# A change to a kernel

A Trainium2 kernel in raw Bass. Each change is traced through the code before it is run; then its result is given, and at the end why.

## The inputs

From the reference program:

~~~python
kernel_name = 'mk_adj_resnorm_d2_adj_r2_5c8205'
~~~

The reference program's inputs, by name, type and shape:

~~~text
x: float32 [2048, 256]
adj: int32 [2048, 2048]
nodemask: int32 [2048]
L0_gnn_h_target: float32 [2048, 256]
L0_gnn_ln1_scale: float32 [256]
L0_gnn_ln1_bias: float32 [256]
L0_gnn_Wq: float32 [256, 256]
L0_gnn_bq: float32 [256]
L0_gnn_Wk: float32 [256, 256]
L0_gnn_bk: float32 [256]
L0_gnn_Wv: float32 [256, 256]
L0_gnn_bv: float32 [256]
L0_gnn_Wo: float32 [256, 256]
L0_gnn_bo: float32 [256]
L0_gnn_ln2_scale: float32 [256]
L0_gnn_ln2_bias: float32 [256]
L0_gnn_W1: float32 [256, 1024]
L0_gnn_W2: float32 [1024, 256]
L1_gnn_W_w: float32 [256, 256]
L1_gnn_W_b: float32 [256]
L1_gnn_a: float32 [64, 1]
~~~

## The kernel

This version passes the check below. Parts that the changes do not touch are left out, as marked.

~~~python
import concourse.bass as bass
from concourse import mybir
from contextlib import ExitStack
P = 128
N = 2048
D = 256
H = 8
HD = D // H
NT = N // P
NC = D // P
FF = 4 * D
NF = FF // P
VW = HD + 1
PAIRS = NT // 2
NU = NT * NT
NV = NU + 6
NS = 2 * H
EPS = 1e-5
NEG = -1e30
EMPTY = -1e29
SLOPE = 0.2
AR = 4
def build(nc, ln1_sc, ln1_bc, bqc_d, Wbc, x, h_target, adj_s, nodemask, ln1_s, ln1_b, Wq, Wk, bk, Wv, bv, Wo, bo,
          ln2_s, ln2_b, W1, W2, Ww, WwT, Wb, att_a, out):
    f32, bf16, i32 = mybir.dt.float32, mybir.dt.bfloat16, mybir.dt.int32
    ALU, ACT, AX = mybir.AluOpType, mybir.ActivationFunctionType, mybir.AxisListType
    ds = bass.ds
    with ExitStack() as ctx:
        def sb(name, shape, dt=f32):
            return ctx.enter_context(nc.sbuf_tensor(name, shape, dt))
        def pb(name, shape):
            return ctx.enter_context(nc.psum_tensor(name, shape, f32))
        def sem(name):
            return ctx.enter_context(nc.semaphore(name))
        xs = sb("xs", [P, NT, D])
        ht = sb("ht", [P, NT, D])
        krows = sb("krows", [P, NT, D])
        vrows = sb("vrows", [P, NT, H * VW])
        qT = sb("qT", [P, NT, NC, P])
        macc = sb("macc", [P, NT, H])
        vmean = sb("vmean", [P, D])
        k_dram = [nc.dram_tensor(f"k_dram{l}", (N, D), f32).ap() for l in range(2)]
        v_dram = [nc.dram_tensor(f"v_dram{l}", (N, H * VW), f32).ap() for l in range(2)]
# ... lines 44 to 70 left out
        before = sb("before", [P, P], bf16)
        nhalf = sb("nhalf", [P, 2 * NT])
# ... lines 73 to 83 left out
        stats = sb("stats", [P, 4, 6])
        mv = sb("mv", [P, 2 * NT, 2])
        mv4 = sb("mv4", [P, 4, 2])
        ve = sb("ve", [P, 2 * NT])
        rstd = sb("rstd", [P, 2 * NT])
# ... lines 89 to 122 left out
        ctx = whole
        Oacc = sb("Oacc", [P, NT, H * VW])
        ctx = ExitStack()
        urow = [sb(f"urow{r}", [P, 2], i32) for r in range(2)]
# ... lines 127 to 134 left out
        Z = [sb(f"Z{r}", [P, H * P]) for r in range(2)]
        Y = sb("Y", [P, H * P])
        Pr = [sb(f"Pr{r}", [P, H * P]) for r in range(2)]
        PTs = [sb(f"PTs{r}", [P, H * P]) for r in range(2)]
        mu = sb("mu", [P, H])
        old = [sb(f"old{r}", [P, H]) for r in range(2)]
        dm = [sb(f"dm{r}", [P, H]) for r in range(2)]
        ea = [sb(f"ea{r}", [P, H]) for r in range(2)]
        ctx.close()
        ctx = ExitStack()
        e8 = sb("e8", [P, NT, H])
        w8 = sb("w8", [P, NT, H])
        l8 = sb("l8", [P, NT, H])
        ctxr = sb("ctxr", [P, 2, D])
        tmpr = sb("tmpr", [P, 2, D])
        z = sb("z", [P, 2, D])
        y = sb("y", [P, 2, D])
        yx = sb("yx", [P, 2, D])
        ctxT = sb("ctxT", [P, 2, NC, P])
        yT = sb("yT", [P, NC, 2, P])
        h1 = sb("h1", [P, NF, 2 * P])
        x1s = sb("x1s", [P, 2, D])
        x1T = sb("x1T", [P, 2, NC, P])
        qrow = sb("qrow", [P, 2, D])
        ctx.close()
        ctx = whole
# ... lines 161 to 166 left out
        adj_ld = [sem(f"adj_ld{r}") for r in range(AR)]
        adj_used, consts, dconsts, waug = sem("adj_used"), sem("consts"), sem("dconsts"), sem("waug")
        ve_ready, rstd_ready = sem("ve_ready"), sem("rstd_ready")
        xn_ready, xn_used, ht_done = sem("xn_ready"), sem("xn_used"), sem("ht_done")
        tx_ready, hT_ready, hT_used = sem("tx_ready"), sem("hT_ready"), sem("hT_used")
# ... lines 172 to 179 left out
        carrier = sem("carrier")
        out_done = sem("out_done")
        S = []
        for l in range(2):
            S.append({n: sem(f"{n}_{l}") for n in (
                "k_got0", "k_got1", "v_got0", "v_got1", "m_got0", "m_got1", "q_got0", "q_got1",
                "listed", "vlisted", "mask_ready", "kt_ready", "kt_done", "s_ready", "s_free",
                "y_ready", "z_ready", "exp_done", "ea_done", "pt_ready", "pt_done",
                "pv_done", "merged", "q_clear")})
        M = [{n: sem(f"{n}_m{l}") for n in (
            "w8_ready", "ctx_ready", "ctxT_ready", "ctxT_done", "wo_ready", "ve_ready",
            "rstd_ready", "y_ready", "yT_ready", "yT_done", "h1_ready", "h1_done", "ff_ready",
            "yx_ready", "x1_ready", "x1T_ready", "x1T_done", "h_ready", "h_done",
            "qrT_ready", "qT_done", "neg_ready", "exp_ready", "out_ready")} for l in range(2)]
        block = ctx.enter_context(nc.Block())
        def meet(e, k):
            e.drain().then_inc(phase, 1)
            e.wait_ge(phase, 5 * k)
        def load4(engine, table, p, top):
            return nc.values_load_multi_w_load_instructions(
                table[0:1, ds(p, 1), :].rearrange("o p f -> o (p f)"), engines=[engine], min_val=0,
                max_val=top)[1]
        def wait_alone(e, semaphore, value):
            e.wait_ge(semaphore, value)
            e.sem_inc(carrier, 1)
        def heads(ap, w):
            return ap.rearrange("p (h w) -> p h w", w=w)
        def values(ap):
            return heads(ap, VW)[:, :, 0:HD]
        def store_rows(g, l, j, n):
            g.dma_start(k_dram[l].rearrange("(p a) w -> p a w", a=NT)[:, ds(j, n), :],
                        krows[:, ds(j, n), :]).then_inc(kv_stored[l], 16)
            g.dma_start(v_dram[l].rearrange("(p a) w -> p a w", a=NT)[:, ds(j, n), :],
                        vrows[:, ds(j, n), :]).then_inc(kv_stored[l], 16)
        SMALL = 16 * 15
        def sync_attention(sp, l):
            s = S[l]
            np_ = sp.value_load(npair[0:1, 0:1], min_val=1, max_val=NU // 2)
            def bring(u, r, j):
                sp.wait_ge(s["s_ready"], u + 1)
                for a in range(4):
                    rows = slice(HD * a, HD * a + HD)
                    sp.dma_start(qz[r][rows, a:H:4, :],
                                 qT[rows, ds(j, 1), :, :].rearrange("p o c t -> p (o c) t")
                                 ).then_inc(s[f"q_got{r}"], 16)
            sp.wait_ge(s["q_clear"], 1)
            tiles = load4(mybir.EngineType.SP, tile4, 0, NT - 1)
            bring(0, 0, tiles[2])
            bring(1, 1, tiles[3])
            with sp.Fori(0, np_) as p:
                tiles = load4(mybir.EngineType.SP, tile4, p + 1, NT - 1)
                bring(p * 2 + 2, 0, tiles[2])
                bring(p * 2 + 3, 1, tiles[3])
            for r in range(2):
                wait_alone(sp, s[f"q_got{r}"], (np_ + 1) * 64)
        @block.sync
        def _(sp):
            sp.dma_start(xs[:, :, :], x.rearrange("(p a) d -> p a d", a=NT)).then_inc(ld_x, 16)
            sp.dma_start(ht[:, :, :], h_target.rearrange("(p a) d -> p a d", a=NT)).then_inc(ld_h, 16)
            adj_v = adj_s.rearrange("(p i j) a -> p i (j a)", i=NT, j=NT)
            for r in range(AR):
                sp.dma_start(adjb[r][:, :], adj_v[:, r, :]).then_inc(adj_ld[r], 16)
            with sp.Fori(1, NT // AR) as it:
                for r in range(AR):
                    sp.wait_ge(adj_used, it * AR + (r + 1 - AR))
                    sp.dma_start(adjb[r][:, :], adj_v[:, ds(it * AR + r, 1), :].rearrange(
                        "p i n -> p (i n)")).then_inc(adj_ld[r], 16)
            meet(sp, 1)
            sync_attention(sp, 0)
            meet(sp, 2)
            with sp.Fori(0, PAIRS) as i:
                sp.wait_ge(M[0]["h_done"], i * 2 + 2)
                store_rows(sp, 1, i * 2, 2)
            sp.wait_ge(kv_stored[1], 32 * PAIRS)
            meet(sp, 3)
            sync_attention(sp, 1)
            meet(sp, 4)
            sp.wait_ge(out_done, 16 * NT // 2)
        def pool_attention(g, l):
            s = S[l]
            np_ = g.value_load(npair[0:1, 0:1], min_val=1, max_val=NU // 2)
            def sources(u, r, c):
                wait_alone(g, s["mask_ready"], u + 1)
                wait_alone(g, s["kt_ready"], u + 1)
                g.tensor_copy(urow[r][:, 0:1], srow[:, ds(c, 1)])
                g.tensor_copy(uinv[r][:, :], invalid[:, ds(c, 1)])
                g.tensor_copy(urow[r][:, 1:2], mrow[:, ds(c, 1)]).then_inc(s["listed"], 1)
                wait_alone(g, s["listed"], u + 1)
                g.indirect_dma_start(Mg[r][:, :], None, adj_s,
                                     bass.IndirectOffsetOnAxis(ap=urow[r][:, 1:2], axis=0)
                                     ).then_inc(s[f"m_got{r}"], 16)
                g.indirect_dma_start(Kg[r][:, :], None, k_dram[l],
                                     bass.IndirectOffsetOnAxis(ap=urow[r][:, 0:1], axis=0)
                                     ).then_inc(s[f"k_got{r}"], 16)
            def gather_values(r):
                g.indirect_dma_start(Vg[r][:, :], None, v_dram[l],
                                     bass.IndirectOffsetOnAxis(ap=vrow[r][:, 0:1], axis=0)
                                     ).then_inc(s[f"v_got{r}"], 16)
            def source_values(u, r, c):
                wait_alone(g, s["pv_done"], u + 1)
                g.tensor_copy(vrow[r][:, 0:1], srow[:, ds(c, 1)]).then_inc(s["vlisted"], 1)
                wait_alone(g, s["vlisted"], u + 2)
                gather_values(r)
            for r in range(2):
                last = g.memset(qz[r][:, :, :], 0.0)
            last.then_inc(s["q_clear"], 1)
            g.memset(PTs[1][:, :], 0.0)
            g.memset(vrow[1][:, :], 0).then_inc(s["vlisted"], 1)
            wait_alone(g, s["vlisted"], 1)
            gather_values(1)
            first = g.value_load(npair[0:1, 3:4], min_val=0, max_val=NU)
            sources(0, 0, first)
            columns = load4(mybir.EngineType.Pool, col4, 0, NU)
            sources(1, 1, columns[0])
            source_values(0, 0, first)
            sources(2, 0, columns[1])
            third = g.value_load(npair[0:1, 1:2], min_val=0, max_val=NU)
            sources(3, 1, third)
            with g.Fori(0, np_) as p:
                columns = load4(mybir.EngineType.Pool, col4, p, NU)
                sources(p * 2 + 4, 0, columns[2])
                source_values(p * 2 + 1, 1, columns[0])
                sources(p * 2 + 5, 1, columns[3])
                source_values(p * 2 + 2, 0, columns[1])
            for n in ("m_got", "k_got"):
                for r in range(2):
                    wait_alone(g, s[f"{n}{r}"], (np_ + 2) * 16)
            for r in range(2):
                wait_alone(g, s[f"v_got{r}"], (np_ + 1) * 16)
        @block.gpsimd
        def _(g):
# ... lines 311 to 327 left out
            g.drain()
            g.affine_select(out=identf[:, :], in_=identf[:, :], compare_op=ALU.not_equal, fill=1.0,
                            base=0, pattern=[[-1, P]], channel_multiplier=1)
            g.affine_select(out=before[:, :], in_=before[:, :], compare_op=ALU.is_ge, fill=0.0,
                            base=-1, pattern=[[1, P]], channel_multiplier=-1)
            g.drain().then_inc(consts, 1)
            g.wait_ge(ve_ready, 1)
            g.tensor_tensor(rstd[:, :], ve[:, :], nhalf[:, :], ALU.pow).then_inc(rstd_ready, 1)
            g.wait_ge(ld_small, SMALL)
            g.drain().then_inc(ht_done, 2)
            g.tensor_tensor(bobc[:, :], bobc[:, :], b1bc[:, :], ALU.add)
            g.drain()
            with g.Fori(0, NT // AR) as it:
                for k in range(AR):
                    j = it * AR + k
                    row = ht[:, ds(j, 1), :].rearrange("p o d -> p (o d)")
                    g.wait_ge(xn_ready, j + 1)
                    g.tensor_tensor(row, xn[k % 2][:, 1, :], s1bc[:, :], ALU.mult)
                    g.drain().then_inc(ht_done, 1)
                    g.tensor_tensor(row, row, bobc[:, :], ALU.add)
                wait_alone(g, kv_done, it * AR + (AR + 2))
                store_rows(g, 0, it * AR, AR)
            g.wait_ge(kv_stored[0], 32 * NT // AR)
            meet(g, 1)
            pool_attention(g, 0)
            meet(g, 2)
            g.memset(krows[:, :, :], 0.0)
            g.memset(qrow[:, :, :], 0.0)
            g.drain()
            g.memset(krows[:, :, 0:D:HD], 1.0)
            g.memset(qrow[:, :, 1:D:HD], 1.0)
            g.drain().then_inc(consts, 1)
            m = M[0]
            def average(i):
                for k in range(2):
                    mine = Oacc[:, ds(i * 2 + k, 1), :].rearrange("p o w -> p (o w)")
                    g.tensor_tensor(heads(ctxr[:, k, :], HD), values(mine),
                                    w8[:, ds(i * 2 + k, 1), :].rearrange("p o h -> p (o h)")
                                    .unsqueeze(2).broadcast_to([P, H, HD]), ALU.mult)
                    g.tensor_tensor(heads(tmpr[:, k, :], HD), heads(vmean[:, :], HD),
                                    e8[:, ds(i * 2 + k, 1), :].rearrange("p o h -> p (o h)")
                                    .unsqueeze(2).broadcast_to([P, H, HD]), ALU.mult)
                g.drain()
                g.tensor_tensor(ctxr[:, :, :], ctxr[:, :, :], tmpr[:, :, :], ALU.add
                                ).then_inc(m["ctx_ready"], 1)
            def rsqrt(count):
                g.wait_ge(m["ve_ready"], count)
                g.tensor_tensor(rstd[:, 0:2], ve[:, 0:2], nhalf[:, 0:2], ALU.pow
                                ).then_inc(m["rstd_ready"], 1)
            def residual(i):
                g.wait_ge(m["y_ready"], i + 1)
                g.tensor_tensor(yx[:, :, :], y[:, :, :], xs[:, ds(i * 2, 2), :], ALU.add
                                ).then_inc(m["yx_ready"], 1)
            g.wait_ge(m["w8_ready"], 1)
            average(0)
            rsqrt(1)
            average(1)
            residual(0)
            rsqrt(2)
            with g.Fori(1, PAIRS - 1) as i:
                rsqrt(i * 2 + 1)
                average(i + 1)
                residual(i)
                rsqrt(i * 2 + 2)
            rsqrt(PAIRS * 2 - 1)
            residual(PAIRS - 1)
            rsqrt(PAIRS * 2)
            meet(g, 3)
            pool_attention(g, 1)
            meet(g, 4)
            m = M[1]
            with g.Fori(0, NT // 2) as it:
                g.wait_ge(m["ve_ready"], it + 1)
                g.tensor_tensor(rstd[:, 0:2], ve[:, 0:2], nhalf[:, 0:2], ALU.pow
                                ).then_inc(m["rstd_ready"], 1)
                wait_alone(g, m["out_ready"], it + 1)
                g.dma_start(out.rearrange("(p a) d -> p a d", a=NT)[:, ds(it * 2, 2), :],
                            ht[:, ds(it * 2, 2), :]).then_inc(out_done, 16)
        def bcast(ap):
            return ap.partition_broadcast(P)
        def act_attention(act, l):
            s = S[l]
            np_ = act.value_load(npair[0:1, 0:1], min_val=1, max_val=NU // 2)
            act.drain().then_inc(s["kt_done"], 1)
            act.drain().then_inc(s["exp_done"], 2)
            act.drain().then_inc(s["ea_done"], 1)
            act.drain().then_inc(s["pt_done"], 1)
            act.preload_act_table(ACT.Exp)
            def keys(u, r):
                act.wait_ge(s["kt_ready"], u + 3)
                act.wait_ge(s["s_ready"], u + 1)
                act.activation(KTs[r][:, :], pKT[:, 0:D], ACT.Copy).then_inc(s["kt_done"], 1)
            def slope(u, r):
                act.wait_ge(s["s_ready"], u + 3)
                act.wait_ge(s["s_free"], u + 2)
                act.activation(Y[:, :], pS[r][:, :], ACT.Copy, scale=SLOPE).then_inc(s["y_ready"], 1)
            def weights(u, r):
                act.wait_ge(s["z_ready"], u + 3)
                act.wait_ge(s["pt_ready"], u + 1)
                act.activation(Pr[r][:, :], Z[r][:, :], ACT.Exp).then_inc(s["exp_done"], 1)
                act.activation(ea[r][:, :], dm[r][:, :], ACT.Exp).then_inc(s["ea_done"], 1)
            def transposed(u, r):
                act.wait_ge(s["pt_ready"], u + 3)
                act.wait_ge(s["pv_done"], u + 1)
                act.activation(PTs[r][:, :], pPT[:, :], ACT.Copy).then_inc(s["pt_done"], 1)
            keys(0, 0)
            keys(1, 1)
            if l == 1:
                slope(0, 0)
                slope(1, 1)
            keys(2, 0)
            with act.Fori(0, np_) as p:
                for r in range(2):
                    u = p * 2 + r
                    weights(u, r)
                    if l == 1:
                        slope(u + 2, r)
                    transposed(u, r)
                    keys(u + 3, 1 - r)
        @block.scalar
        def _(act):
            def small(dst, src):
                act.dma_start(dst, src).then_inc(ld_small, 16)
            for c in range(NC):
                rows = slice(P * c, P * c + P)
# ... lines 453 to 479 left out
            with act.Fori(0, NT // 2) as it:
                def scale(j, r):
                    act.wait_ge(tx_ready, j + 1)
                    act.wait_ge(hT_used, j + 1)
                    for i in range(2):
                        for c in range(NC):
                            last = act.activation(
                                hT[r][:, i, c, :], pS[r][:, (2 * i + c) * P:(2 * i + c + 1) * P],
                                ACT.Identity, bias=b1c[:, c:c + 1], scale=s1c[:, c:c + 1])
                    last.then_inc(hT_ready, 1)
                def queries(j, r):
                    act.wait_ge(qp_ready, j + 1)
                    for c in range(NC):
                        last = act.activation(
                            qT[:, ds(j, 1), c, :].rearrange("p o t -> p (o t)"),
                            (pKT, pO)[r][:, c * P:(c + 1) * P],
                            ACT.Identity, bias=bqc[:, c:c + 1], scale=float(HD) ** -0.5)
                    last.then_inc(q_done, 1)
# ... lines 498 to 505 left out
            act.preload_act_table(ACT.Gelu_apprx_tanh)
            def turned(i, src, dst, ready, done):
                act.wait_ge(m[ready], i + 1)
                act.activation(dst, src, ACT.Copy).then_inc(m[done], 1)
            def turned_ctx(i):
                turned(i, pS[0][:, 0:512], ctxT[:, :, :, :].rearrange("p k c t -> p (k c t)"),
                       "ctxT_ready", "ctxT_done")
            def turned_y(i):
                turned(i, pS[1][:, 0:512], yT[:, :, :, :].rearrange("p c k t -> p (c k t)"),
                       "yT_ready", "yT_done")
            def turned_x1(i):
                act.wait_ge(m["x1_ready"], i + 1)
                act.activation(xs[:, ds(i * 2, 2), :], x1s[:, :, :], ACT.Copy)
                turned(i, pKT[:, :], x1T[:, :, :, :].rearrange("p k c t -> p (k c t)"),
                       "x1T_ready", "x1T_done")
            def turned_q(i):
                turned(i, pKT[:, :], qT[:, ds(i * 2, 2), :, :].rearrange("p k c t -> p (k c t)"),
                       "qrT_ready", "qT_done")
            def gelu(i):
                for f in range(NF // 2):
                    act.wait_ge(m["h1_ready"], i * (NF // 2) + (f + 1))
                    act.activation(h1[:, 2 * f:2 * f + 2, :].rearrange("p f t -> p (f t)"),
                                   (pS[1][:, 512:1024], pPT[:, 0:512])[f % 2],
                                   ACT.Gelu_apprx_tanh).then_inc(m["h1_done"], 1)
            act.drain().then_inc(m["qT_done"], 1)
            turned_ctx(0)
            turned_y(0)
            gelu(0)
            turned_ctx(1)
            turned_y(1)
            with act.Fori(1, PAIRS - 1) as i:
                gelu(i)
                turned_x1(i - 1)
                turned_ctx(i + 1)
                turned_y(i + 1)
                turned_q(i - 1)
            gelu(PAIRS - 1)
            turned_x1(PAIRS - 2)
            turned_q(PAIRS - 2)
            turned_x1(PAIRS - 1)
            turned_q(PAIRS - 1)
            meet(act, 3)
            act_attention(act, 1)
            meet(act, 4)
            m = M[1]
            with act.Fori(0, NT // 2) as it:
                act.wait_ge(m["neg_ready"], it + 1)
                act.activation(tmpr[:, :, :], tmpr[:, :, :], ACT.Exp).then_inc(m["exp_ready"], 1)
        def vector_attention(v, l):
            s = S[l]
            np_ = v.value_load(npair[0:1, 0:1], min_val=1, max_val=NU // 2)
            v.memset(macc[:, :, :], NEG)
            v.memset(Oacc[:, :, :], 0.0)
            for r in range(2):
                v.memset(ea[r][:, :], 1.0)
            v.memset(pO[:, 0:H * VW], 0.0)
            v.drain().then_inc(s["mask_ready"], 2)
            v.drain().then_inc(s["s_free"], 2)
            v.drain().then_inc(s["z_ready"], 2)
            def per_tile(a, j):
                return a[:, ds(j, 1), :].rearrange("p o w -> p (o w)")
            def mask(u, r, half):
                v.wait_ge(s[f"m_got{r}"], half * 16 + 16)
                v.wait_ge(s["s_ready"], u + 1)
                v.tensor_scalar(Mb[r][:, :], Mg[r][:, :], 0.0, uinv[r][:, 0:1], ALU.is_equal, ALU.max
                                ).then_inc(s["mask_ready"], 1)
            def leak(u, r):
                v.wait_ge(s["y_ready"], u + 1)
                v.wait_ge(s["exp_done"], u + 1)
                v.tensor_tensor(Z[r][:, :], pS[r][:, :], Y[:, :], ALU.max).then_inc(s["s_free"], 1)
            def add(u, j):
                mine = per_tile(Oacc, j)
                v.wait_ge(s["pv_done"], u + 3)
                v.tensor_tensor(mine, mine, pO[:, 0:H * VW], ALU.add).then_inc(s["merged"], 1)
            def rescale(u, r, j):
                mine = per_tile(Oacc, j)
                v.wait_ge(s["ea_done"], u + 2)
                v.tensor_tensor(heads(mine, VW), heads(mine, VW),
                                ea[r][:, :].unsqueeze(2).broadcast_to([P, H, VW]), ALU.mult)
            def step(u, r, tiles):
# ... lines 586 to 596 left out
                v.tensor_tensor(heads(Z[r][:, :], P), heads(scores[:, :], P),
                                kept.unsqueeze(2).broadcast_to([P, H, P]), ALU.subtract
                                ).then_inc(s["z_ready"], 1)
                add(u - 2, tiles[0])
# ... lines 601 to 604 left out
            if l == 1:
                leak(0, 0)
            with v.Fori(0, np_) as p:
                tiles = load4(mybir.EngineType.DVE, tile4, p, NT - 1)
                for r in range(2):
# ... lines 610 to 615 left out
                v.drain()
                add(np_ * 2 + (r - 2), tiles[r])
        def averaging_weights(v, ready):
            sums = Oacc[:, :, :].rearrange("p j (h w) -> p j h w", w=VW)[:, :, :, HD]
            v.tensor_scalar(e8[:, :, :], macc[:, :, :], EMPTY, None, ALU.is_lt)
            v.drain()
            v.tensor_tensor(l8[:, :, :], e8[:, :, :], sums, ALU.add)
            v.tensor_scalar(w8[:, :, :], e8[:, :, :], -1.0, 1.0, ALU.mult, ALU.add)
            v.drain()
            v.reciprocal(l8[:, :, :], l8[:, :, :])
            v.drain()
            v.tensor_tensor(w8[:, :, :], w8[:, :, :], l8[:, :, :], ALU.mult).then_inc(ready, 1)
        def averages(v, j0, dst):
            for k in range(2):
                j = ds(j0 + k, 1)
                v.tensor_tensor(heads(dst[:, k, :], HD),
                                values(Oacc[:, j, :].rearrange("p o w -> p (o w)")),
                                w8[:, j, :].rearrange("p o h -> p (o h)").unsqueeze(2)
                                .broadcast_to([P, H, HD]), ALU.mult)
                v.tensor_tensor(heads(tmpr[:, k, :], HD), heads(vmean[:, :], HD),
                                e8[:, j, :].rearrange("p o h -> p (o h)").unsqueeze(2)
                                .broadcast_to([P, H, HD]), ALU.mult)
            v.drain()
            v.tensor_tensor(dst[:, :, :], dst[:, :, :], tmpr[:, :, :], ALU.add)
            v.drain()
        def statistics(v, rows, ready):
            v.drain()
            for k in range(2):
                v.bn_stats(stats[:, k, :], rows[:, k, :])
            v.drain()
            for k in range(2):
                v.bn_aggr(mv[:, k, :], stats[:, k, :])
            v.drain()
            v.tensor_scalar(ve[:, 0:2], mv[:, 0:2, 1], EPS, None, ALU.add).then_inc(ready, 1)
        def between(v):
            m = M[0]
            def norm2(i, count):
                v.wait_ge(m["wo_ready"], i + 1)
                v.tensor_tensor(z[:, :, :], pS[0][:, 512:1024].rearrange("p (k d) -> p k d", k=2),
                                ht[:, ds(i * 2, 2), :], ALU.add)
                statistics(v, z, m["ve_ready"])
                v.wait_ge(m["rstd_ready"], count)
                for k in range(2):
                    v.tensor_scalar(y[:, k, :], z[:, k, :], mv[:, k, 0:1], rstd[:, k:k + 1],
                                    ALU.subtract, ALU.mult)
                v.drain()
                for k in range(2):
                    v.scalar_tensor_tensor(y[:, k, :], y[:, k, :], tm[:, ds(i * 2 + k, 1)],
                                           s2bc[:, :], ALU.mult, ALU.mult)
                v.drain()
                for k in range(2):
                    v.scalar_tensor_tensor(y[:, k, :], b2bc[:, :], tm[:, ds(i * 2 + k, 1)],
                                           y[:, k, :], ALU.mult, ALU.add)
                v.drain().then_inc(m["y_ready"], 1)
            def norm3(i, count):
                v.wait_ge(m["yx_ready"], i + 1)
                v.wait_ge(m["ff_ready"], i + 1)
                v.tensor_tensor(z[:, :, :], pPT[:, 512:1024].rearrange("p (k d) -> p k d", k=2),
                                yx[:, :, :], ALU.add)
                statistics(v, z, m["ve_ready"])
                v.wait_ge(m["rstd_ready"], count)
                for k in range(2):
                    v.tensor_scalar(x1s[:, k, :], z[:, k, :], mv[:, k, 0:1], rstd[:, k:k + 1],
                                    ALU.subtract, ALU.mult)
                v.drain().then_inc(m["x1_ready"], 1)
            def values_scores(i):
                for k in range(2):
                    v.wait_ge(m["h_ready"], i * 2 + (k + 1))
                    j, h = i * 2 + k, (pO, pS[1])[k]
                    v.tensor_tensor(values(vrows[:, ds(j, 1), :].rearrange("p o d -> p (o d)")),
                                    heads(h[:, 0:D], HD), heads(bh[:, 0:D], HD), ALU.add)
                    v.tensor_tensor(qrow[:, k, 0:D:HD], h[:, D:D + H], bh[:, D:D + H], ALU.add)
                    v.tensor_tensor(krows[:, ds(j, 1), 1:D:HD].rearrange("p o h -> p (o h)"),
                                    h[:, D + H:D + NS], bh[:, D + H:D + NS], ALU.add)
                    v.drain().then_inc(m["h_done"], 1)
            averaging_weights(v, m["w8_ready"])
            v.wait_ge(ld_late, 16 * 7)
            v.wait_ge(consts, 2)
            norm2(0, 1)
            norm2(1, 2)
            with v.Fori(1, PAIRS - 1) as i:
                norm3(i - 1, i * 2 + 1)
                values_scores(i - 1)
                norm2(i + 1, i * 2 + 2)
            norm3(PAIRS - 2, PAIRS * 2 - 1)
            values_scores(PAIRS - 2)
            norm3(PAIRS - 1, PAIRS * 2)
            values_scores(PAIRS - 1)
            v.wait_ge(vm_ready, 2)
            v.tensor_copy(vmean[:, :], pS[0][:, 0:D])
        def ending(v):
            m = M[1]
            averaging_weights(v, m["w8_ready"])
            v.drain()
            with v.Fori(0, NT // 2) as it:
                j0 = it * 2
                averages(v, j0, ctxr)
                v.tensor_scalar(tmpr[:, :, :], ctxr[:, :, :], 0.0, None, ALU.min
                                ).then_inc(m["neg_ready"], 1)
                v.scalar_tensor_tensor(y[:, :, :].rearrange("p k d -> p (k d)"),
                                       ctxr[:, :, :].rearrange("p k d -> p (k d)"), 0.0,
                                       xs[:, ds(j0, 2), :].rearrange("p k d -> p (k d)"),
                                       ALU.max, ALU.add)
                v.drain()
                v.wait_ge(m["exp_ready"], it + 1)
                v.scalar_tensor_tensor(y[:, :, :].rearrange("p k d -> p (k d)"),
                                       tmpr[:, :, :].rearrange("p k d -> p (k d)"), -1.0,
                                       y[:, :, :].rearrange("p k d -> p (k d)"), ALU.add, ALU.add)
                statistics(v, y, m["ve_ready"])
                v.wait_ge(m["rstd_ready"], it + 1)
                for k in range(2):
                    v.tensor_scalar(ht[:, ds(j0 + k, 1), :].rearrange("p o d -> p (o d)"), y[:, k, :],
                                    mv[:, k, 0:1], rstd[:, k:k + 1], ALU.subtract, ALU.mult)
                v.drain().then_inc(m["out_ready"], 1)
        @block.vector
        def _(v):
            v.wait_ge(ld_x, 16)
            v.wait_ge(ld_h, 16)
            with v.Fori(0, NT // 2) as it:
                for k in range(2):
                    for i, src in enumerate((xs, ht)):
                        v.bn_stats(stats[:, 2 * k + i, :],
                                   src[:, ds(it * 2 + k, 1), :].rearrange("p o d -> p (o d)"))
                v.drain()
                for k in range(4):
                    v.bn_aggr(mv4[:, k, :], stats[:, k, :])
                v.drain()
                v.tensor_copy(mv[:, ds(it * 4, 4), :], mv4[:, :, :])
            v.drain()
            v.tensor_scalar(ve[:, :], mv[:, :, 1], EPS, None, ALU.add).then_inc(ve_ready, 1)
            v.wait_ge(ld_small, SMALL)
            v.tensor_scalar(tm[:, :], nmi[:, :], 1.0, None, ALU.is_equal)
            v.tensor_scalar(bqc[:, :], bqc[:, :], float(HD) ** -0.5, None, ALU.mult)
            v.wait_ge(consts, 1)
            v.tensor_copy(identb[:, :], identf[:, :])
            v.tensor_scalar(negi[:, :, :], identf[:, :].unsqueeze(1).broadcast_to([P, 4, P]), NEG,
                            None, ALU.mult)
            for c in range(NC):
                for q in range(4):
                    rows = slice(HD * q, HD * q + HD)
                    for i in range(2):
                        h = i * H + 4 * c + q
                        v.tensor_copy(ablk[rows, c, h:h + 1], acol[rows, i:i + 1])
            v.tensor_copy(bhm[:, :, :], bhc[:, :].unsqueeze(2).broadcast_to([P, NC, P]))
            v.drain().then_inc(dconsts, 1)
            v.drain().then_inc(kv_done, 2)
            v.wait_ge(rstd_ready, 1)
            with v.Fori(0, NT // AR) as it:
                def normalise(j, r):
                    v.wait_ge(xn_used, j + 1)
                    v.wait_ge(ht_done, j + 1)
                    for i, src in enumerate((xs, ht)):
                        last = v.tensor_scalar(
                            xn[r][:, i, :], src[:, ds(j, 1), :].rearrange("p o d -> p (o d)"),
                            mv[:, ds(j * 2 + i, 1), 0:1].rearrange("p o d -> p (o d)"),
                            rstd[:, ds(j * 2 + i, 1)], ALU.subtract, ALU.mult)
                    last.then_inc(xn_ready, 1)
                def edges(j, k):
                    v.wait_ge(adj_ld[k], it * 16 + 16)
                    v.tensor_reduce(anyf[:, ds(j * NT, NT)],
                                    adjb[k][:, :].rearrange("p (j a) -> p j a", a=P), AX.X, ALU.max,
                                    apply_absolute_value=True).then_inc(adj_used, 1)
                def keys_values(j, r):
                    v.wait_ge(kvp_ready, j + 1)
                    kvp = pPT[:, 512 * r:512 * r + 512]
                    v.scalar_tensor_tensor(krows[:, ds(j, 1), :].rearrange("p o d -> p (o d)"),
                                           kvp[:, 0:D], tm[:, ds(j, 1)], bkv[:, 0:D],
                                           ALU.mult, ALU.add)
                    v.scalar_tensor_tensor(values(vrows[:, ds(j, 1), :].rearrange("p o d -> p (o d)")),
                                           heads(kvp[:, D:2 * D], HD), tm[:, ds(j, 1)],
                                           heads(bkv[:, D:2 * D], HD),
                                           ALU.mult, ALU.add).then_inc(kv_done, 1)
                for half in range(AR // 2):
                    pair = [(it * AR + (2 * half + r), r) for r in range(2)]
# ... lines 790 to 795 left out
            v.drain()
            v.tensor_scalar(any16[:, :], anyf[:, :], 0.0, None, ALU.is_gt).then_inc(any_ready, 1)
            v.wait_ge(pos_ready, 1)
            v.scalar_tensor_tensor(place[:, :], pS[0][:, 512:512 + NU], 1.0, any16[:, :],
# ... lines 800 to 897 left out
        def mean_values(pe):
            for j in range(NT):
                last = pe.matmul(heads(pS[0][:, 0:D], HD), onesm[:, :], values(vrows[:, j, :]),
                                 start=(j == 0), stop=(j == NT - 1))
            last.then_inc(vm_ready, 1)
# ... lines 903 to 909 left out
            def turn_keys(u, r, half):
                pe.wait_ge(s[f"k_got{r}"], half * 16 + 16)
                pe.wait_ge(s["kt_done"], u + 1)
                for c in range(NC):
                    last = pe.transpose(pKT[:, c * P:(c + 1) * P], Kg[r][:, c * P:(c + 1) * P],
                                        identf[:, :])
                last.then_inc(s["kt_ready"], 1)
# ... lines 917 to 930 left out
            def turn_weights(u, r):
                pe.wait_ge(s["exp_done"], u + 3)
                pe.wait_ge(s["pt_done"], u + 1)
                for h in range(H):
                    last = pe.transpose(pPT[:, h * P:(h + 1) * P], Pr[r][:, h * P:(h + 1) * P],
                                        identf[:, :])
                last.then_inc(s["pt_ready"], 1)
            def weigh(u, r, half):
                pe.wait_ge(s["pt_done"], u + 2)
                pe.wait_ge(s[f"v_got{r}"], half * 16 + 16)
                pe.wait_ge(s["merged"], u + 2)
                for h in range(H):
                    last = pe.matmul(pO[:, h * VW:(h + 1) * VW], PTs[r][:, h * P:(h + 1) * P],
                                     Vg[r][:, h * VW:(h + 1) * VW], start=True, stop=True)
                last.then_inc(s["pv_done"], 1)
# ... lines 946 to 958 left out
        def dense(pe):
            m = M[0]
            def turn(dst, rows, order, ready):
                for b, (k, c) in enumerate(order):
                    last = pe.transpose(dst[:, b * P:(b + 1) * P], rows[:, k, c * P:(c + 1) * P],
                                        identf[:, :])
                last.then_inc(ready, 1)
            by_tile = [(k, c) for k in range(2) for c in range(NC)]
            by_chunk = [(k, c) for c in range(NC) for k in range(2)]
            def project_out(i):
                pe.wait_ge(m["ctx_ready"], i + 1)
                turn(pS[0], ctxr, by_tile, m["ctxT_ready"])
                pe.wait_ge(m["ctxT_done"], i + 1)
                for k in range(2):
                    for c in range(NC):
                        last = pe.matmul(pS[0][:, 512 + D * k:512 + D * (k + 1)], ctxT[:, k, c, :],
                                         wo[:, c, :], start=(c == 0), stop=(c == NC - 1))
                last.then_inc(m["wo_ready"], 1)
            def turn_y(i):
                pe.wait_ge(m["y_ready"], i + 1)
                turn(pS[1], y, by_chunk, m["yT_ready"])
            def widen(i):
                pe.wait_ge(m["yT_done"], i + 1)
                for f in range(NF):
                    if f % 2 == 0 and f >= 4:
                        pe.wait_ge(m["h1_done"], i * (NF // 2) + (f // 2 - 1))
                    bank = (pS[1][:, 512:1024], pPT[:, 0:512])[(f // 2) % 2]
                    for c in range(NC):
                        last = pe.matmul(bank[:, (f % 2) * 2 * P:(f % 2 + 1) * 2 * P],
                                         w1[:, c, f * P:(f + 1) * P],
                                         yT[:, c, :, :].rearrange("p k t -> p (k t)"),
                                         start=(c == 0), stop=(c == NC - 1))
                    if f % 2:
                        last.then_inc(m["h1_ready"], 1)
            def narrow(i):
                pe.wait_ge(m["h1_done"], i * (NF // 2) + NF // 2)
                for k in range(2):
                    for f in range(NF):
                        last = pe.matmul(pPT[:, 512 + D * k:512 + D * (k + 1)],
                                         h1[:, f, k * P:(k + 1) * P], w2[:, f, :],
                                         start=(f == 0), stop=(f == NF - 1))
                last.then_inc(m["ff_ready"], 1)
            def project_values(i):
                pe.wait_ge(m["x1_ready"], i + 1)
                pe.wait_ge(m["qT_done"], i + 1)
                turn(pKT, x1s, by_tile, m["x1T_ready"])
                pe.wait_ge(m["x1T_done"], i + 1)
                for k in range(2):
                    for c in range(NC):
                        last = pe.matmul((pO, pS[1])[k][:, 0:D + NS], x1T[:, k, c, :], wwT[:, c, :],
                                         start=(c == 0), stop=(c == NC - 1))
                    last.then_inc(m["h_ready"], 1)
            def turn_queries(i):
                pe.wait_ge(m["h_done"], i * 2 + 2)
                turn(pKT, qrow, by_tile, m["qrT_ready"])
            project_out(0)
            turn_y(0)
            widen(0)
            project_out(1)
            narrow(0)
            turn_y(1)
            with pe.Fori(1, PAIRS - 1) as i:
                widen(i)
                project_values(i - 1)
                project_out(i + 1)
                narrow(i)
                pe.wait_ge(m["h_done"], i * 2)
                turn_y(i + 1)
                turn_queries(i - 1)
            widen(PAIRS - 1)
            project_values(PAIRS - 2)
            narrow(PAIRS - 1)
            turn_queries(PAIRS - 2)
            project_values(PAIRS - 1)
            turn_queries(PAIRS - 1)
            pe.wait_ge(m["qT_done"], PAIRS + 1)
            mean_values(pe)
        @block.tensor
        def _(pe):
            pe.drain().then_inc(xn_used, 2)
            pe.drain().then_inc(hT_used, 2)
            pe.wait_ge(consts, 1)
            pe.wait_ge(ld_w, 16 * 6)
            with pe.Fori(0, NT // 2) as it:
                def turn(j, r):
                    pe.wait_ge(xn_ready, j + 1)
                    pe.wait_ge(hT_ready, j + 1)
                    for i in range(2):
                        for c in range(NC):
                            last = pe.transpose(pS[r][:, (2 * i + c) * P:(2 * i + c + 1) * P],
                                                xn[r][:, i, c * P:(c + 1) * P], identf[:, :])
                    last.then_inc(tx_ready, 1)
                    pe.drain().then_inc(xn_used, 1)
# ... lines 1052 to 1118 left out
def kernel(x, adj, nodemask, L0_gnn_h_target, L0_gnn_ln1_scale, L0_gnn_ln1_bias, L0_gnn_Wq,
# ... lines 1120 to 1125 left out
    def by_chunk(a, width):
        return np.asarray(a).reshape(-1, width).T
# ... lines 1128 to 1139 left out
    args = {k: nc.dram_tensor(f"in_{k}", a.shape, mybir.dt.from_np(a.dtype),
                              kind="ExternalInput").ap() for k, a in host.items()}
    args["out"] = nc.dram_tensor("out_0", (N, D), mybir.dt.float32, kind="ExternalOutput").ap()
# ... lines 1143 to 1146 left out
~~~

## The check

Each version is built for the chip and then run in the instruction-level simulator with its race detector on. The run must end, and the outputs must be finite and agree with the reference within bounds. A version can fail by a data race, a semaphore race, a deadlock, NaN or inf, wrong values, a read of memory that it has not written, or a refusal by the build. The simulator fills memory that was never written with NaN and refuses most reads of bytes that still belong to an earlier tile.

## Change 1, to the kernel above

~~~diff
--- before.py
+++ after.py
@@ -145,6 +145,8 @@
         e8 = sb("e8", [P, NT, H])
         w8 = sb("w8", [P, NT, H])
         l8 = sb("l8", [P, NT, H])
+        negmean = sb("negmean", [P, NT])
+        shift = sb("shift", [P, NT])
         ctxr = sb("ctxr", [P, 2, D])
         tmpr = sb("tmpr", [P, 2, D])
         z = sb("z", [P, 2, D])
@@ -190,7 +192,7 @@
             "w8_ready", "ctx_ready", "ctxT_ready", "ctxT_done", "wo_ready", "ve_ready",
             "rstd_ready", "y_ready", "yT_ready", "yT_done", "h1_ready", "h1_done", "ff_ready",
             "yx_ready", "x1_ready", "x1T_ready", "x1T_done", "h_ready", "h_done",
-            "qrT_ready", "qT_done", "neg_ready", "exp_ready", "out_ready")} for l in range(2)]
+            "qrT_ready", "qT_done", "mean_ready", "c_ready", "relu_done", "exp_ready", "out_ready")} for l in range(2)]
         block = ctx.enter_context(nc.Block())
         def meet(e, k):
             e.drain().then_inc(phase, 1)
@@ -211,6 +213,8 @@
                         krows[:, ds(j, n), :]).then_inc(kv_stored[l], 16)
             g.dma_start(v_dram[l].rearrange("(p a) w -> p a w", a=NT)[:, ds(j, n), :],
                         vrows[:, ds(j, n), :]).then_inc(kv_stored[l], 16)
+        def mean_part(j):
+            return qT[:, ds(j, 1), :, :].rearrange("p o c t -> p (o c t)")
         SMALL = 16 * 15
         def sync_attention(sp, l):
             s = S[l]
@@ -254,7 +258,11 @@
             meet(sp, 3)
             sync_attention(sp, 1)
             meet(sp, 4)
-            sp.wait_ge(out_done, 16 * NT // 2)
+            with sp.Fori(0, PAIRS) as i:
+                sp.wait_ge(M[1]["out_ready"], i + 1)
+                sp.dma_start(out.rearrange("(p a) d -> p a d", a=NT)[:, ds(i * 2, 2), :],
+                             krows[:, ds(i * 2, 2), :]).then_inc(out_done, 16)
+            sp.wait_ge(out_done, 16 * PAIRS)
         def pool_attention(g, l):
             s = S[l]
             np_ = g.value_load(npair[0:1, 0:1], min_val=1, max_val=NU // 2)
@@ -351,12 +359,6 @@
             meet(g, 1)
             pool_attention(g, 0)
             meet(g, 2)
-            g.memset(krows[:, :, :], 0.0)
-            g.memset(qrow[:, :, :], 0.0)
-            g.drain()
-            g.memset(krows[:, :, 0:D:HD], 1.0)
-            g.memset(qrow[:, :, 1:D:HD], 1.0)
-            g.drain().then_inc(consts, 1)
             m = M[0]
             def average(i):
                 for k in range(2):
@@ -380,8 +382,15 @@
                                 ).then_inc(m["yx_ready"], 1)
             g.wait_ge(m["w8_ready"], 1)
             average(0)
+            g.wait_ge(m["ctxT_ready"], 1)
+            average(1)
+            g.memset(qrow[:, :, :], 0.0)
+            g.drain()
+            g.memset(qrow[:, :, 1:D:HD], 1.0)
             rsqrt(1)
-            average(1)
+            g.memset(krows[:, :, :], 0.0)
+            g.drain()
+            g.memset(krows[:, :, 0:D:HD], 1.0).then_inc(consts, 1)
             residual(0)
             rsqrt(2)
             with g.Fori(1, PAIRS - 1) as i:
@@ -396,13 +405,20 @@
             pool_attention(g, 1)
             meet(g, 4)
             m = M[1]
-            with g.Fori(0, NT // 2) as it:
-                g.wait_ge(m["ve_ready"], it + 1)
-                g.tensor_tensor(rstd[:, 0:2], ve[:, 0:2], nhalf[:, 0:2], ALU.pow
+            g.wait_ge(m["w8_ready"], 1)
+            with g.Fori(0, PAIRS) as i:
+                for k in range(2):
+                    last = g.tensor_tensor(heads(mean_part(i * 2 + k), HD), heads(vmean[:, :], HD),
+                                           e8[:, ds(i * 2 + k, 1), :].rearrange("p o h -> p (o h)")
+                                           .unsqueeze(2).broadcast_to([P, H, HD]), ALU.mult)
+                last.then_inc(m["mean_ready"], 1)
+            with g.Fori(0, PAIRS) as i:
+                pair = ds(i * 2, 2)
+                wait_alone(g, m["ve_ready"], i + 1)
+                g.tensor_tensor(rstd[:, pair], ve[:, pair], nhalf[:, 0:2], ALU.pow)
+                g.drain()
+                g.tensor_tensor(shift[:, pair], negmean[:, pair], rstd[:, pair], ALU.mult
                                 ).then_inc(m["rstd_ready"], 1)
-                wait_alone(g, m["out_ready"], it + 1)
-                g.dma_start(out.rearrange("(p a) d -> p a d", a=NT)[:, ds(it * 2, 2), :],
-                            ht[:, ds(it * 2, 2), :]).then_inc(out_done, 16)
         def bcast(ap):
             return ap.partition_broadcast(P)
         def act_attention(act, l):
@@ -529,9 +545,9 @@
                                    ACT.Gelu_apprx_tanh).then_inc(m["h1_done"], 1)
             act.drain().then_inc(m["qT_done"], 1)
             turned_ctx(0)
+            turned_ctx(1)
             turned_y(0)
             gelu(0)
-            turned_ctx(1)
             turned_y(1)
             with act.Fori(1, PAIRS - 1) as i:
                 gelu(i)
@@ -548,9 +564,25 @@
             act_attention(act, 1)
             meet(act, 4)
             m = M[1]
-            with act.Fori(0, NT // 2) as it:
-                act.wait_ge(m["neg_ready"], it + 1)
-                act.activation(tmpr[:, :, :], tmpr[:, :, :], ACT.Exp).then_inc(m["exp_ready"], 1)
+            def exponentials(i):
+                e = vrows[:, ds(i * 2, 2), 0:D]
+                wait_alone(act, m["c_ready"], i + 1)
+                act.activation(e, krows[:, ds(i * 2, 2), :], ACT.Relu, scale=-1.0
+                               ).then_inc(m["relu_done"], 1)
+                wait_alone(act, m["relu_done"], i + 1)
+                act.activation(e, e, ACT.Exp, scale=-1.0).then_inc(m["exp_ready"], 1)
+            def normalised(i):
+                wait_alone(act, m["rstd_ready"], i + 1)
+                for k in range(2):
+                    j = i * 2 + k
+                    last = act.activation(krows[:, ds(j, 1), :], ht[:, ds(j, 1), :], ACT.Identity,
+                                          bias=shift[:, ds(j, 1)], scale=rstd[:, ds(j, 1)])
+                last.then_inc(m["out_ready"], 1)
+            exponentials(0)
+            with act.Fori(0, PAIRS - 1) as i:
+                exponentials(i + 1)
+                normalised(i)
+            normalised(PAIRS - 1)
         def vector_attention(v, l):
             s = S[l]
             np_ = v.value_load(npair[0:1, 0:1], min_val=1, max_val=NU // 2)
@@ -625,19 +657,6 @@
             v.reciprocal(l8[:, :, :], l8[:, :, :])
             v.drain()
             v.tensor_tensor(w8[:, :, :], w8[:, :, :], l8[:, :, :], ALU.mult).then_inc(ready, 1)
-        def averages(v, j0, dst):
-            for k in range(2):
-                j = ds(j0 + k, 1)
-                v.tensor_tensor(heads(dst[:, k, :], HD),
-                                values(Oacc[:, j, :].rearrange("p o w -> p (o w)")),
-                                w8[:, j, :].rearrange("p o h -> p (o h)").unsqueeze(2)
-                                .broadcast_to([P, H, HD]), ALU.mult)
-                v.tensor_tensor(heads(tmpr[:, k, :], HD), heads(vmean[:, :], HD),
-                                e8[:, j, :].rearrange("p o h -> p (o h)").unsqueeze(2)
-                                .broadcast_to([P, H, HD]), ALU.mult)
-            v.drain()
-            v.tensor_tensor(dst[:, :, :], dst[:, :, :], tmpr[:, :, :], ALU.add)
-            v.drain()
         def statistics(v, rows, ready):
             v.drain()
             for k in range(2):
@@ -690,9 +709,10 @@
                     v.drain().then_inc(m["h_done"], 1)
             averaging_weights(v, m["w8_ready"])
             v.wait_ge(ld_late, 16 * 7)
+            norm2(0, 1)
+            v.wait_ge(m["yT_ready"], 1)
+            norm2(1, 2)
             v.wait_ge(consts, 2)
-            norm2(0, 1)
-            norm2(1, 2)
             with v.Fori(1, PAIRS - 1) as i:
                 norm3(i - 1, i * 2 + 1)
                 values_scores(i - 1)
@@ -705,28 +725,60 @@
             v.tensor_copy(vmean[:, :], pS[0][:, 0:D])
         def ending(v):
             m = M[1]
+            def average(i):
+                for k in range(2):
+                    j = ds(i * 2 + k, 1)
+                    v.tensor_tensor(heads(krows[:, j, :].rearrange("p o d -> p (o d)"), HD),
+                                    values(Oacc[:, j, :].rearrange("p o w -> p (o w)")),
+                                    w8[:, j, :].rearrange("p o h -> p (o h)").unsqueeze(2)
+                                    .broadcast_to([P, H, HD]), ALU.mult)
+            def fill(i):
+                pair = krows[:, ds(i * 2, 2), :].rearrange("p k d -> p (k d)")
+                v.wait_ge(m["mean_ready"], i + 1)
+                v.tensor_tensor(pair, pair, qT[:, ds(i * 2, 2), :, :].rearrange("p k c t -> p (k c t)"),
+                                ALU.add).then_inc(m["c_ready"], 1)
+            def positive(i):
+                v.scalar_tensor_tensor(ht[:, ds(i * 2, 2), :], krows[:, ds(i * 2, 2), :], 0.0,
+                                       xs[:, ds(i * 2, 2), :], ALU.max, ALU.add)
+            def negative(i):
+                v.wait_ge(m["exp_ready"], i + 1)
+                v.scalar_tensor_tensor(ht[:, ds(i * 2, 2), :], vrows[:, ds(i * 2, 2), 0:D], -1.0,
+                                       ht[:, ds(i * 2, 2), :], ALU.add, ALU.add)
+            def moments(i):
+                for k in range(2):
+                    v.bn_stats(stats[:, k, :], ht[:, ds(i * 2 + k, 1), :].rearrange("p o d -> p (o d)"))
+            def gather_moments():
+                for k in range(2):
+                    v.bn_aggr(mv[:, k, :], stats[:, k, :])
+            def hand_over(i):
+                v.tensor_scalar(negmean[:, ds(i * 2, 2)], mv[:, 0:2, 0], -1.0, None, ALU.mult)
+                v.tensor_scalar(ve[:, ds(i * 2, 2)], mv[:, 0:2, 1], EPS, None, ALU.add
+                                ).then_inc(m["ve_ready"], 1)
             averaging_weights(v, m["w8_ready"])
             v.drain()
-            with v.Fori(0, NT // 2) as it:
-                j0 = it * 2
-                averages(v, j0, ctxr)
-                v.tensor_scalar(tmpr[:, :, :], ctxr[:, :, :], 0.0, None, ALU.min
-                                ).then_inc(m["neg_ready"], 1)
-                v.scalar_tensor_tensor(y[:, :, :].rearrange("p k d -> p (k d)"),
-                                       ctxr[:, :, :].rearrange("p k d -> p (k d)"), 0.0,
-                                       xs[:, ds(j0, 2), :].rearrange("p k d -> p (k d)"),
-                                       ALU.max, ALU.add)
+            average(0)
+            v.drain()
+            fill(0)
+            v.drain()
+            positive(0)
+            with v.Fori(0, PAIRS - 1) as i:
+                average(i + 1)
+                negative(i)
                 v.drain()
-                v.wait_ge(m["exp_ready"], it + 1)
-                v.scalar_tensor_tensor(y[:, :, :].rearrange("p k d -> p (k d)"),
-                                       tmpr[:, :, :].rearrange("p k d -> p (k d)"), -1.0,
-                                       y[:, :, :].rearrange("p k d -> p (k d)"), ALU.add, ALU.add)
-                statistics(v, y, m["ve_ready"])
-                v.wait_ge(m["rstd_ready"], it + 1)
-                for k in range(2):
-                    v.tensor_scalar(ht[:, ds(j0 + k, 1), :].rearrange("p o d -> p (o d)"), y[:, k, :],
-                                    mv[:, k, 0:1], rstd[:, k:k + 1], ALU.subtract, ALU.mult)
-                v.drain().then_inc(m["out_ready"], 1)
+                fill(i + 1)
+                moments(i)
+                v.drain()
+                positive(i + 1)
+                gather_moments()
+                v.drain()
+                hand_over(i)
+            negative(PAIRS - 1)
+            v.drain()
+            moments(PAIRS - 1)
+            v.drain()
+            gather_moments()
+            v.drain()
+            hand_over(PAIRS - 1)
         @block.vector
         def _(v):
             v.wait_ge(ld_x, 16)
@@ -1012,9 +1064,10 @@
                 pe.wait_ge(m["h_done"], i * 2 + 2)
                 turn(pKT, qrow, by_tile, m["qrT_ready"])
             project_out(0)
+            pe.wait_ge(m["ve_ready"], 1)
+            project_out(1)
             turn_y(0)
             widen(0)
-            project_out(1)
             narrow(0)
             turn_y(1)
             with pe.Fori(1, PAIRS - 1) as i:
~~~

### Trace

1. The hunks, in order.
 - SBUF gains `negmean` and `shift`, each [P, 16] fp32, 128 bytes per partition together.
 - M loses `neg_ready` and gains `mean_ready`, `c_ready`, `relu_done`.
 - `mean_part` views `qT` tile j as 256 columns.
 - SP stores `krows` pairs to `out` after `out_ready`.
 - Pool, layer 0: `average(1)` moves ahead of `rsqrt(1)`, and the `qrow`/`krows` memsets move among the first steps.
 - Pool, layer 1: writes means into `qT`, then `rstd` and `shift` per pair.
 - ACT, layer 0: `turned_ctx(1)` moves up. ACT, layer 1: Relu, Exp, Identity on `krows`, `vrows`, `ht`.
 - DVE: `averages` goes; `norm2(1)` gains a `yT_ready` wait; `consts` is waited later; `ending` is rewritten as a pipeline.
 - PE: `project_out(1)` moves before `turn_y(0)`, behind `ve_ready` 1.

2. Can `average(1)` overwrite `ctxr` while PE reads it? `g.wait_ge(m["ctxT_ready"], 1)` follows the last of the four transposes that read `ctxr`, and matmuls complete in order. That count also requires `ctx_ready` 1, so the add that read `tmpr` has completed. Both buffers are free.

3. Does `project_out(1)` hit a bank in use? Its transposes write `pS[0][:, 0:512]`, whose ACT read ended at `ctxT_done` 1, waited in `project_out(0)`. Its products write `pS[0][:, 512:1024]`, which `norm2(0)` reads into `z`. `statistics` begins with `v.drain()`, so `pe.wait_ge(m["ve_ready"], 1)` puts that read first. `ctxT` is rewritten after `ctxT_ready` 2, which completes after the older matmuls.

4. Can `norm2(1)` overwrite `y` under a reader? PE reads `y` in `turn_y(0)`; `v.wait_ge(m["yT_ready"], 1)` closes that reader. Pool's `residual(0)` precedes `rsqrt(2)`, and `y` is written only after `rstd_ready` 2.

5. Is there a wait cycle in the layer 0 prologue? By hand: `ctx_ready` 1, `ctxT_ready` 1, `ctx_ready` 2; ACT `ctxT_done` 1; PE `wo_ready` 1; DVE `ve_ready` 1; PE second turn; ACT `ctxT_done` 2; `wo_ready` 2. Pool gives `rstd_ready` 1, DVE `y_ready` 1, PE `yT_ready` 1, DVE `ve_ready` 2, Pool `rstd_ready` 2. Every link has an earlier producer. In trip i=1, `rsqrt(3)` needs `norm3(0)` and so `ff_ready` 1, after PE turned context 1; `average(2)` is ordered.

6. Are the constant rows ready? `qrow` zero, drain, ones; later `krows` zero, drain, ones with `then_inc(consts, 1)`. The second drain covers the `qrow` ones. DVE waits `consts` 2 before its first `values_scores`. Earlier `krows` DMA reads ended at the `kv_stored[0]` wait.

7. Layer 1 means: `e8` is written before two DVE drains, then `w8_ready` rises; Pool waits for 1. `vmean` was copied before phase 3. SP waits all `q_got` before phase 4, so no DMA reads `qT` still. Pair 0 gives `mean_ready` 1 and pair 7 gives 8; `fill` asks for exactly these.

8. ACT: does Exp read Relu's output safely? `wait_alone(act, m["relu_done"], i + 1)` stands between them. Since -relu(-c) is min(c,0), the value is the wanted exponential. `vrows[..., 0:D]` fits in 264 columns, its value DMAs having ended. Relu and Exp share a set by the Trainium skill's page "ScalarE: Activation LUTs".

9. `normalised(i)` overwrites `krows` pair i. DVE's `positive(i)` reads it earlier and drains before `ve_ready` i+1, hence before `rstd_ready` i+1. Pool drains between `rstd` and `shift`. `shift` = -mean·rstd suits the Identity affine. SP's store waits `out_ready` i+1, reaching 8 at the last pair. The DMA never meets a later `krows` write of the same pair.

10. DVE's own chain, by hand. Prologue: `average(0)`, drain, `fill(0)`, drain, `positive(0)`, which writes `ht` tiles 0 and 1. No drain follows. Trip i=0 begins `average(1)`, then `negative(0)`, which reads and rewrites `ht` tiles 0 and 1. What completes `positive(0)` first?
 - `average(1)` writes `krows` tiles 2 and 3 and waits for nothing.
 - `v.wait_ge(m["exp_ready"], i + 1)` at 1 leads back to ACT Exp, Relu, `c_ready` 1, which `fill(0)` raised before `positive(0)` was issued. It says nothing of `positive(0)`.
 - The Fori entry supplies nothing printed as a completion wait.
 The first `v.drain()` of the trip stands after `negative(0)`.

11. Is the same pair guarded in other trips? Middle trip i=3: `positive(4)`, `gather_moments()`, `v.drain()`, `hand_over(3)`; then trip 4 runs `average(5)`, `negative(4)`. The drain covers `ht` pair 4. Last: `positive(7)` in trip 6 is drained before `negative(7)`. Only pair 0 lacks the drain.

12. Does engine order suffice? The Trainium skill's page "VectorE: DVE Perf Modes" says the automatic pipeline flush does not make a same-engine read-after-write safe, and that a semaphore or one intervening DVE op removed the stale read on silicon. Two `average(1)` multiplies do intervene, so the values are likely right on a chip. That is a measured remedy; an ordering check going by semaphores and drains finds no edge. The removed code had `v.drain()` between these same two operations on `y`.

13. Remaining DVE accesses: `fill(i+1)` reads `krows` after the trip's first drain; `moments(i)` reads `ht` after it; `gather_moments` and `hand_over` each follow a drain. `stats` and `mv` rewrites come after drained readers. The added 128 bytes are small.

14. Weighing: the moved prologue, the hand-overs between engines and the arithmetic all close. One hole is left, on every schedule: `positive(0)` writes `ht` pair 0 and `negative(0)` uses it with neither drain nor semaphore between. Values would probably stay finite and correct, so the first failure to expect is a report of a race on `ht`. The doubt is whether the intervening multiplies count as ordering.

Verdict before the run: it fails with a data race (chance of passing: 36 in 100).

### Result

The version failed with a data race.

~~~text
RaceCondition: Single-core race (core 0)
READ(ht) without proper synchronization with prior op WRITE(ht) which is DVE instruction #1305, but this READ is only synchronized with DVE instructions through #1304.
Prior Instruction I-3273 : DVE TensorScalarPtr out=[dt.float32@ht_set:[[4096, 128], [1, 512]]] in=[dt.float32@krows_set:[[4096, 128], [1, 512]], 0, dt.float32@xs_set:[[4096, 128], [1, 512]]] op0=AluOpType.max reverse0=False op1=AluOpType.add reverse1=False apply_transpose=False is_tensor_scalar_addr=False is_scalar_tensor_tensor=True is_tensor_tensor_scan=False negate_second_output=False 
Current Instruction I-3332 : DVE TensorScalarPtr out=[dt.float32@ht_set:R[DVE_tmp_3330][[4096, 128], [1, 512]]] in=[dt.float32@vrows_set:R[DVE_tmp_3337][[4224, 128], [264, 2], [1, 256]], -1, dt.float32@ht_set:R[DVE_tmp_3330][[4096, 128], [1, 512]]] op0=AluOpType.add reverse0=False op1=AluOpType.add reverse1=False apply_transpose=False is_tensor_scalar_addr=False is_scalar_tensor_tensor=True is_tensor_tensor_scan=False negate_second_output=False 
~~~

## Trying a fix

Step 10 found this fault. The prior write of `ht`, DVE instruction #1305 (I-3273), is `positive(0)`; the current one, I-3332, is `negative(i)` reading `ht`, synchronized only through #1304. A `v.drain()` after `positive(0)`, before the loop, must supply the missing completion.

~~~diff
--- before.py
+++ after.py
@@ -762,4 +762,5 @@
             v.drain()
             positive(0)
+            v.drain()
             with v.Fori(0, PAIRS - 1) as i:
                 average(i + 1)
~~~

The drain completes `positive(0)` before `negative(0)` touches `ht`. Later pairs already have the drain before `hand_over(i)`, and the last pair has that of trip 6. A drain alters no semaphore count, buffer or wait, so it adds no deadlock or space risk. What remains is a second fault hidden in the layer 1 hand-overs through `krows`, `rstd` or the `out` stores; their recounted order closes, so a pass is likely. Chance of passing: 88 in 100.

The patched version passed the check.

The pass confirms that the seam before trip 0 was the one fault this check still met, and that the layer 1 hand-overs the forecast doubted hold there; the patched version was not run on a chip. The patch makes the ordering itself and keeps the pipeline that the change built.

## Why change 1 failed

The rule that decides the case is that issue order on one engine does not make a read-after-write safe; it comes from the Trainium skill's page "VectorE: DVE Perf Modes" and from the check. Before the change, a `v.drain()` stood between the two operations on `y` in every trip. That page also measured that one intervening DVE op removes the stale read, so a chip would likely read right values; this was not run.

The trace in hindsight. Step 10 decided it, and step 11 correctly limited the hole to pair 0. The result settles the doubt left in step 14: the intervening multiplies do not count as ordering for this checker.

Step 7 miscounts in "`e8` is written before two DVE drains": `averaging_weights` has three drains between the write of `e8` and the increment of `w8_ready`. The conclusion stands. Its phase 3 claim for `vmean` rests on the left-out calls around `between`. The pass of the patched version agrees with the trace, which named no second fault.

To carry over. When a loop is software-pipelined and its first stage is peeled off, check the seam between prologue and trip 0 for the drain or semaphore wait that each later trip inherits from its predecessor. A cross-engine wait covers a same-engine write only if its chain of increments starts at the completion of that write or of something ordered after it.
